# A change to a kernel

A Trainium2 kernel in raw Bass. Each change is traced through the code before it is run; then its result is given, and at the end why.

## The inputs

From the reference program:

~~~python
kernel_name = 'mk_audio_tower_d4_tok_audfeat1024_r4_0fc6c4'
~~~

The reference program's inputs, by name, type and shape:

~~~text
x: float32 [32, 375, 80]
L0_tok_W1: float32 [640, 256]
L0_tok_b1: float32 [256]
L0_tok_W2: float32 [256, 256]
L0_tok_b2: float32 [256]
L0_tok_gamma: float32 [256]
L0_tok_beta: float32 [256]
L0_attn_ln_g: float32 [256]
L0_attn_ln_b: float32 [256]
L0_attn_w_qkv: float32 [768, 256]
L0_attn_b_qkv: float32 [768]
L0_attn_w_ent: float32 [1, 256]
L0_attn_b_ent: float32 [1]
L0_attn_w_out: float32 [256, 256]
L0_attn_b_out: float32 [256]
L0_ffn_weight_int8: int8 [256, 256]
L0_ffn_weight_scale: float32 [256, 1]
L0_ffn_bias: float32 [256]
L1_attn_Wqkv: float32 [256, 768]
L1_attn_bqkv: float32 [768]
L1_attn_Wproj: float32 [256, 256]
L1_attn_bproj: float32 [256]
L1_ffn_w_freq_real: float32 [256, 256]
L1_ffn_w_freq_imag: float32 [256, 256]
L1_ffn_bias: float32 [256]
L2_attn_w_attn: float32 [256, 768]
L2_attn_w_proj: float32 [256, 256]
L2_attn_lambda_q1: float32 [8]
L2_attn_lambda_q2: float32 [8]
L2_attn_lambda_k1: float32 [8]
L2_attn_lambda_k2: float32 [8]
L2_attn_gamma: float32 [16]
L2_ffn_Wr: float32 [256, 8]
L2_ffn_W1: float32 [8, 256, 1024]
L2_ffn_W2: float32 [8, 1024, 256]
L3_attn_W_in: float32 [256, 1024]
L3_attn_conv_w: float32 [512, 4]
L3_attn_conv_b: float32 [512]
L3_attn_W_x: float32 [512, 48]
L3_attn_W_dt: float32 [16, 512]
L3_attn_b_dt: float32 [512]
L3_attn_A_log: float32 [512, 16]
L3_attn_D: float32 [512]
L3_attn_W_out: float32 [512, 256]
L3_attn_gamma: float32 [256]
L3_attn_beta: float32 [256]
L3_ffn_gw1: float32 [64, 256]
L3_ffn_gb1: float32 [64]
L3_ffn_gw2: float32 [8, 64]
L3_ffn_gb2: float32 [8]
L3_ffn_qWm: float32 [256, 256]
L3_ffn_qU: float32 [8, 256, 16]
L3_ffn_qS: float32 [8, 16]
L3_ffn_qV: float32 [8, 16, 256]
L3_ffn_qb: float32 [256]
L3_ffn_kWm: float32 [256, 256]
L3_ffn_kU: float32 [8, 256, 16]
L3_ffn_kS: float32 [8, 16]
L3_ffn_kV: float32 [8, 16, 256]
L3_ffn_kb: float32 [256]
L3_ffn_vWm: float32 [256, 256]
L3_ffn_vU: float32 [8, 256, 16]
L3_ffn_vS: float32 [8, 16]
L3_ffn_vV: float32 [8, 16, 256]
L3_ffn_vb: float32 [256]
L3_ffn_oWm: float32 [256, 256]
L3_ffn_oU: float32 [8, 256, 16]
L3_ffn_oS: float32 [8, 16]
L3_ffn_oV: float32 [8, 16, 256]
L3_ffn_ob: float32 [256]
~~~

## The kernel

This version passes the check below. Parts that the changes do not touch are left out, as marked.

~~~python
import math
from contextlib import ExitStack
import numpy as np
import concourse.bass as bass
from concourse import mybir
F32 = mybir.dt.float32
BF16 = mybir.dt.bfloat16
I8 = mybir.dt.int8
I32 = mybir.dt.int32
U32 = mybir.dt.uint32
ACT = mybir.ActivationFunctionType
ALU = mybir.AluOpType
AX = mybir.AxisListType
P = 128
# ... lines 15 to 17 left out
T = 93
# ... lines 19 to 22 left out
GT = GU * T
HEADS, HD = 16, 16
MASKED = -1.0e30
ROUND = 1.5 * 2.0 ** 23
class Chain:
    def __init__(self, eng, sem, base=0):
        self.eng, self.sem, self.base = eng, sem, base
    def link(self, ins):
        self.base = self.base + 1
        ins.then_inc(self.sem, 1)
        self.eng.wait_ge(self.sem, self.base)
class Scope:
# ... lines 35 to 43 left out
    def sb(self, name, shape, dt=F32):
        return self.stack.enter_context(self.nc.sbuf_tensor(f"{self.name}_{name}", shape, dt))
    def ps(self, name, shape, dt=F32):
        return self.stack.enter_context(self.nc.psum_tensor(f"{self.name}_{name}", shape, dt))
    def sem(self, name):
        self.semaphores.append(self.nc.alloc_semaphore(f"{self.name}_{name}"))
        return self.semaphores[-1]
def constants(nc, top, shared):
    shared["ident"] = ident = top.sb("ident", [P, P])
    shared["ident16"] = ident16 = top.sb("ident16", [P, P], BF16)
# ... lines 54 to 56 left out
    shared["sent"] = nc.dram_tensor("moe_sent", (TILES * ROWS, D), F32, kind="Internal").ap()
    with Scope(nc, "const") as s:
        filled = s.sem("filled")
        with nc.Block() as block:
            @block.gpsimd
            def _(pool):
# ... lines 63 to 66 left out
                pool.affine_select(out=ident[:, :], in_=ident[:, :], compare_op=ALU.not_equal, fill=1.0, base=0,
                                   pattern=[[-1, P]], channel_multiplier=1).then_inc(filled, 1)
            @block.vector
            def _(dve):
                dve.wait_ge(filled, 4)
                dve.tensor_copy(ident16[:, :], ident[:, :]).then_inc(filled, 1)
                dve.wait_ge(filled, 5)
def tokenizer(nc, shared, dram):
# ... lines 75 to 77 left out
    rows = [P, P, BLOCK - 2 * P]
    with Scope(nc, "tok") as s:
# ... lines 80 to 106 left out
        with nc.Block() as block:
            @block.sync
            def _(sync):
                for half in range(2):
                    for c in range(3):
                        sync.dma_start(w1[0:rows[c], half, c, :],
                                       dram["tok_W1"][half, c * P:c * P + rows[c], :]).then_inc(w_loaded, 16)
# ... lines 114 to 117 left out
            def _(act):
                for part in range(4):
                    for c in range(3):
                        act.dma_start(frames[0:rows[c], c, 8 * part:8 * part + 8, :],
                                      dram["frames"][c * P:c * P + rows[c], 8 * part:8 * part + 8, :]
                                      ).then_inc(frames_loaded[part], 16)
# ... lines 124 to 140 left out
            def _(pe):
                pe.wait_ge(w_loaded, 7 * 16)
                def layers(g):
                    for m in range(DC):
                        pe.wait_ge(first_relu, 2 * g)
                        for n in range(6):
                            half, c = n // 3, n % 3
                            mm = pe.matmul(ps1[:, m, 0:GT], w1[0:rows[c], half, c, m * P:(m + 1) * P],
                                           frames[0:rows[c], c, bass.ds(g * GU, GU), half:half + T],
# ... lines 150 to 158 left out
                for part in range(4):
                    pe.wait_ge(frames_loaded[part], 48)
                    with pe.Fori(0, G // 4) as i:
                        layers(G // 4 * part + i)
# ... lines 163 to 214 left out
def norm_statistics_dve(dve, n, source, eps, first_only=False):
# ... lines 216 to 226 left out
    steps.base = 3
# ... lines 228 to 237 left out
def norm_root_pool(pool, n, minus_half):
    pool.wait_ge(n.spread, 1)
    for part in (slice(0, GU), slice(GU, B)):
        pool.tensor_tensor(n.rstd[0:T, part], n.tmp[0:T, 0, part], minus_half[0:T, part], ALU.pow).then_inc(n.rooted, 1)
# ... lines 242 to 266 left out
                       scale=1.0 if scale is None else scale[:, c:c + 1]).then_inc(n.xT_ready, 1)
class Attention:
    def __init__(self, s, maps, causal, exp_scale):
        self.maps, self.causal, self.exp_scale = maps, causal, exp_scale
        self.width = D // maps
        self.variants = P // 2 // self.width
        self.units = maps // 4
        self.banks_o = maps // HEADS
        self.q_all = s.sb("q_all", [P, DC, B * T])
        self.k_all = s.sb("k_all", [P, DC, B * T])
        self.v = s.sb("v", [P, B, HEADS, HD + 1])
        self.q = s.sb("q", [P, 2, DC, self.variants, T])
        self.k = s.sb("k", [P, 2, DC, T])
        self.only = s.sb("only", [P, self.variants])
        self.sel = s.sb("sel", [P, maps, T], BF16)
        self.negmax = s.sb("negmax", [P, maps])
        self.split_width = 2 * maps if maps == HEADS else 2 * maps + 2
        self.split = s.sb("split", [P, self.split_width], BF16)
        self.merged = causal and 2 * maps + T <= P
        self.maxT = s.sb("maxT", [P, T], BF16)
        self.probs = s.sb("probs", [P, 4, GT])
        self.rden = s.sb("rden", [P, self.banks_o, HEADS])
        self.ctx = s.sb("ctx", [P, 2, D])
# ... lines 290 to 295 stand in the diff
        self.ps_t = s.ps("scoresT", [P, 2, 512])
        self.ps_o = s.ps("outputs", [P, 2, 512])
        self.ps_g = s.ps("general", [P, 2, 512])
        self.const_ready = s.sem("att_const")
        self.q_done = s.sem("q_done")
        self.k_done = s.sem("k_done")
        self.v_done = s.sem("v_done")
        self.q_ready = s.sem("q_ready")
        self.k_ready = s.sem("k_ready")
        self.v_ready = s.sem("v_ready")
        self.v_gated = None
        self.ranks_ready = None
# ... lines 308 to 313 stand in the diff
        self.scoredT = s.sem("scoredT")
        self.probs_ready = s.sem("probs_ready")
        self.weighed = s.sem("weighed")
        self.outputs_read = s.sem("outputs_read")
        self.ctx_ready = s.sem("ctx_ready")
        self.ctx_turned = s.sem("ctx_turned")
        self.ctxT_ready = s.sem("ctxT_ready")
        self.out_done = s.sem("out_done")
        self.added = s.sem("added")
        self.biased = s.sem("biased")
        self.half_split = s.sem("half_split")
        self.step = s.sem("att_step")
    def place(self, w):
        pair, half = w // 2, w % 2
        pairs = self.units // 2 // DC
        return pair // pairs, half, pair % pairs * 4
    def first_map(self, w):
        c, half, v = self.place(w)
        return (2 * c + half) * self.variants + v
def over_utterances(eng, body):
    body(0, 0, True, False)
    with eng.Fori(0, B // 2 - 1) as i:
        for j in range(2):
            body(2 * i + j + 1, 1 - j, False, False)
    body(B - 1, 1, False, True)
def attention_constants_pool(pool, a):
    pool.memset(a.sel[:, :, :], 0.0).then_inc(a.const_ready, 1)
    pool.memset(a.v[:, :, :, HD:HD + 1], 1.0).then_inc(a.const_ready, 1)
    pool.memset(a.maxT[:, :], 0.0).then_inc(a.const_ready, 1)
    pool.memset(a.split[:, :], 0.0).then_inc(a.const_ready, 1)
    pool.wait_ge(a.const_ready, 4)
    for part in range(2):
        pool.affine_select(out=a.sel[:, :, :], in_=a.sel[:, :, :], compare_op=ALU.not_equal, fill=1.0,
                           base=-part * a.maps, pattern=[[-1, a.maps], [0, T]],
                           channel_multiplier=1).then_inc(a.const_ready, 1)
        pool.wait_ge(a.const_ready, 5 + part)
    if a.causal:
        masks = [(a.mask_q[:, :, :], -1, 0, [0, 4])]
        if a.merged:
            masks.append((a.maxT[:, :], 1, 2 * a.maps, None))
        else:
            masks.append((a.mask_k[:, :, :], 1, 0, [0, 4]))
        for m, _, first, _ in masks:
            if not first:
                pool.memset(m, 0.0).then_inc(a.const_ready, 1)
        pool.wait_ge(a.const_ready, 7 if a.merged else 8)
        for m, sign, first, maps in masks:
            pool.affine_select(out=m, in_=m, compare_op=ALU.is_ge, fill=MASKED, base=sign * first,
                               pattern=([maps] if maps else []) + [[sign, T]], channel_multiplier=-sign
                               ).then_inc(a.const_ready, 1)
        if a.merged:
            pool.affine_select(out=a.sel[:, :, :], in_=a.sel[:, :, :], compare_op=ALU.not_equal, fill=1.0,
                               base=-2 * a.maps, pattern=[[0, a.maps], [-1, T]],
                               channel_multiplier=1).then_inc(a.const_ready, 1)
def attention_constants_dve(dve, a, ident):
# ... lines 369 to 374 stand in the diff
    dve.sem_inc(a.outputs_read, 3 - a.banks_o)
def attention_constants_ready(a):
    return 10 if a.causal else 6
def attention_pool(pool, a, root=None):
    pool.wait_ge(a.step, 1)
    pool.wait_ge(a.q_ready, DC * G)
    pool.wait_ge(a.k_ready, DC * G)
    def cut(b, buf, c):
        pool.wait_ge(a.scoredT, a.units * b + (c + 1) * a.units // DC)
        pool.tensor_tensor(a.q[:, buf, c, :, :],
                           a.q_all[:, c, bass.ds(b * T, T)].unsqueeze(1).broadcast_to([P, a.variants, T]),
# ... lines 386 to 396 left out
    cut(2, 0, 0)
    with pool.Fori(0, B // 2 - 2) as i:
        for j in range(2):
            step(2 * i + j + 1, 1 - j)
    step(B - 3, 1)
    cut(B - 1, 1, 1)
    if root is not None:
        for b in (B - 3, B - 2, B - 1):
            root(b)
def attention_pe(pe, a, ident, ident16, w_out, before_out=None, extra_out=None):
# ... lines 407 to 423 stand in the diff
        pe.wait_ge(a.split_ready, b + 1)
        if not first:
            pe.wait_ge(a.added, b - 1)
        pe.transpose(a.ps_g[0:a.split_width, 0, :].bitcast(BF16)[:, 0:T], a.split[0:T, :],
                     ident16[0:T, 0:T]).then_inc(a.max_turned, 1)
    def scores_t(b, buf, p):
        pe.wait_ge(a.probs_ready, b * a.units + (2 * p + 2))
        masked = a.causal and not a.merged
        if masked:
            for half in range(2):
                pe.matmul(a.ps_t[0:T, half, 0:GT], ident16[:, 0:T], a.mask_k[:, :, :], start=True, stop=False,
                          skip_group_check=True)
        for half in range(2):
            c, _, v = a.place(2 * p + half)
            rows = slice(half * P // 2, (half + 1) * P // 2)
            pe.matmul(a.ps_t[0:T, half, 0:GT], a.k[rows, buf, c, :], a.q[rows, buf, c, v:v + 4, :], start=not masked,
                      stop=False, skip_group_check=True)
        if p == 0:
            pe.wait_ge(a.maxT_ready, b + 1)
        for half in range(2):
            for j in range(4):
                mm = pe.matmul(a.ps_t[0:T, half, j * T:(j + 1) * T], a.sel[:, a.first_map(2 * p + half) + j, :],
                               a.maxT[:, :], start=False, stop=True, skip_group_check=True)
            mm.then_inc(a.scoredT, 1)
    def weigh(b, buf, w):
        if w == 0:
            pe.wait_ge(a.outputs_read, b + 1)
        pe.wait_ge(a.probs_ready, b * a.units + (w + 3))
        for j in range(4):
            m = a.first_map(w) + j
            if a.banks_o == 1:
                h, bank = m, buf
            else:
                h, bank = m // 2, m % 2
            mm = pe.matmul(a.ps_o[0:T, bank, h * (HD + 1):(h + 1) * (HD + 1)], a.probs[0:T, w % 4, j * T:(j + 1) * T],
                           a.v[0:T, b, h, :], start=True, stop=True, skip_group_check=True)
        mm.then_inc(a.weighed, 1)
    def turn_ctx(b, buf, first):
        pe.wait_ge(a.ctx_ready, b + 1)
        if not first:
# ... lines 464 to 466 left out
        for c in range(DC):
            mm = pe.transpose(a.ps_g[:, 1, c * T:(c + 1) * T], a.ctx[0:T, buf, c * P:(c + 1) * P], ident[0:T, 0:T])
        mm.then_inc(a.ctx_turned, 1)
    def project(b, first, last):
        pe.wait_ge(a.ctxT_ready, b + 1)
        if not first:
            pe.wait_ge(a.added, b)
        if not last:
            pe.wait_ge(a.maxT_ready, b + 2)
        if before_out is not None:
            before_out(b)
        for c in range(DC):
            mm = pe.matmul(a.ps_g[0:T, 0, 0:D], a.ctxT[:, c, :], w_out[:, c, :], start=(c == 0),
# ... lines 480 to 483 left out
    def utterance(b, buf, first, last, second=False):
        pairs = a.units // 2
        for p in range(pairs):
            if not last:
                scores(b + 1, 1 - buf, p)
            if p == pairs - 1 and not first:
# ... lines 490 to 494 left out
            if p == pairs - 1 and not first:
                project(b - 1, second, False)
        weigh(b, buf, a.units - 2)
        weigh(b, buf, a.units - 1)
# ... lines 499 to 501 left out
    for p in range(a.units // 2):
# ... lines 503 to 507 left out
def attention_act(act, a, ctx_scale=None, extra=None):
    def ctx_t(b):
        act.wait_ge(a.ctx_turned, b + 1)
        act.wait_ge(a.out_done, b)
        if ctx_scale is None:
            act.activation(a.ctxT[:, :, :], a.ps_g[:, 1, 0:DC * T], ACT.Copy).then_inc(a.ctxT_ready, 1)
        else:
            act.activation(a.ctxT[:, :, :], a.ps_g[:, 1, 0:DC * T], ACT.Copy,
                           scale=ctx_scale).then_inc(a.ctxT_ready, 1)
    def utterance(b, buf, first, last):
        for w in range(a.units):
            n = b * a.units + w
            act.wait_ge(a.scoredT, n + (2 * a.units + 1))
            act.wait_ge(a.weighed, n + 1)
            act.activation(a.probs[0:T, w % 4, :], a.ps_t[0:T, w % 2, 0:GT], ACT.Exp,
                           scale=a.exp_scale).then_inc(a.probs_ready, 1)
            if w == a.units - 3 and not first:
                ctx_t(b - 1)
                if extra is not None:
                    extra(b - 1)
    over_utterances(act, utterance)
    ctx_t(B - 1)
# ... lines 530 to 540 stand in the diff
        dve.wait_ge(a.half_split, b + 1)
        dve.tensor_tensor(a.split[0:T, a.maps:2 * a.maps], a.negmax[0:T, :], a.split[0:T, 0:a.maps],
                          ALU.subtract).then_inc(a.split_ready, 1)
        dve.wait_ge(a.split_ready, b + 1)
    def max_t(b):
        dve.wait_ge(a.max_turned, b + 1)
        dve.wait_ge(a.scoredT, a.units * (b + 2))
        dve.tensor_copy(a.maxT[0:2 * a.maps, :], a.ps_g[0:2 * a.maps, 0, :].bitcast(BF16)[:, 0:T]).then_inc(a.maxT_ready, 1)
    def behind(b, buf, p):
        if p == 0:
            dve.wait_ge(a.weighed, 4 + a.units * (b + 1))
            steps.begin(b)
        if p < len(contexts):
            contexts[p](b, buf)
        if p == len(contexts) - 1:
            steps.end()
        if p == len(contexts) and finish is not None:
            finish(b, buf)
# ... lines 559 to 566 stand in the diff
            split(b + 1)
        if not first:
            add(b - 1)
        if not last:
# ... lines 571 to 578 stand in the diff
    for p in range(a.units // 2):
        behind(B - 1, 1, p)
    add(B - 1)
    if shared is not None:
        measure_dve(dve, shared, B - 1, a.added, B)
class GroupSteps:
    def __init__(self, eng, sem, base, per):
        self.eng, self.sem, self.base, self.per = eng, sem, base, per
    def begin(self, g):
        self.g, self.n = g, 0
        return self
    def link(self, ins):
        self.n += 1
        ins.then_inc(self.sem, 1)
        self.eng.wait_ge(self.sem, self.g * self.per + (self.base + self.n))
    def end(self):
        assert self.n == self.per, (self.n, self.per)
def load_rows(eng, tile, vector, sem, rows=T):
    eng.dma_start(tile, vector.partition_broadcast(rows)).then_inc(sem, 16)
def project_group_pe(pe, a, n, g, last, w_qkv, v_cols, ident):
    pe.wait_ge(n.xT_ready, 2 * g + 2)
    for what, (bank, done, read) in enumerate(((a.ps_s, a.q_done, a.q_ready), (a.ps_t, a.k_done, a.k_ready))):
# ... lines 601 to 608 left out
    for u in range(GU):
        values_free_pe(pe, a, g, u)
        for c in range(DC):
            mm = pe.matmul(a.ps_g[0:T, u % 2, 0:v_cols], n.xT[:, c, u * T:(u + 1) * T],
# ... lines 613 to 619 left out
def queries_keys_act(act, a, g, q_bias, k_bias):
    for kept, bank, done, ready, bias in ((a.q_all, a.ps_s, a.q_done, a.q_ready, q_bias),
                                          (a.k_all, a.ps_t, a.k_done, a.k_ready, k_bias)):
# ... lines 623 to 626 left out
def gated_attention(nc, shared, dram):
    hidden, ident, ident16, minus_half = (shared[k] for k in ("hidden", "ident", "ident16", "minus_half"))
    TEMPERATURE, OUT_SCALE, EPS, EPS2 = 0.1, 0.1, 1e-5, 1e-6
    with Scope(nc, "gattn") as s:
        n = Norm(s, shared["stat"])
        a = Attention(s, HEADS, True, 1.0 / (math.sqrt(HD) * TEMPERATURE))
# ... lines 633 to 646 left out
        with nc.Block() as block:
# ... lines 648 to 684 left out
            def _(pe):
# ... lines 686 to 689 left out
                attention_pe(pe, a, ident, ident16, w_out)
            @block.vector
            def _(dve):
# ... lines 693 to 708 left out
                def group(g, last):
# ... lines 710 to 712 left out
                    for u in range(GU):
                        dve.wait_ge(a.v_done, GU * g + u + 1)
                        steps.link(dve.tensor_tensor(gate[0:T, 0, u:u + 1], a.ps_g[0:T, u % 2, D:D + 1], b_ent[0:T, :],
                                                     ALU.add))
                        dve.tensor_tensor(a.v[0:T, GU * g + u, :, 0:HD],
                                          a.ps_g[0:T, u % 2, 0:D].rearrange("p (h e) -> p h e", h=HEADS),
                                          v_bias[0:T, :].rearrange("p (h e) -> p h e", h=HEADS),
                                          ALU.add).then_inc(a.v_ready, 1)
                    dve.sem_inc(gate_in, 1)
# ... lines 722 to 732 left out
                def context(b, buf):
                    outputs = a.ps_o[0:T, buf, 0:HEADS * (HD + 1)].rearrange("p (h e) -> p h e", h=HEADS)
                    steps.link(dve.reciprocal(a.rden[0:T, 0, :], outputs[:, :, HD]))
                    steps.link(dve.tensor_tensor(a.ctx[0:T, buf, :].rearrange("p (h e) -> p h e", h=HEADS),
                                                 outputs[:, :, 0:HD],
                                                 a.rden[0:T, 0, :].unsqueeze(2).broadcast_to([T, HEADS, HD]), ALU.mult))
                    dve.sem_inc(a.ctx_ready, 1)
                    dve.sem_inc(a.outputs_read, 1)
                contexts = (context,)
                def add(b):
                    dve.wait_ge(a.out_done, b + 1)
                    dve.tensor_tensor(summed[0:T, :], a.ps_g[0:T, 0, 0:D], o_bias[0:T, :], ALU.add).then_inc(a.biased, 1)
# ... lines 745 to 749 left out
def quantised_linear(nc, shared, dram):
    hidden, ident, ident16, minus_half = (shared[k] for k in ("hidden", "ident", "ident16", "minus_half"))
    TE = T + 1
    with Scope(nc, "quant") as s:
# ... lines 754 to 766 left out
        ps_t = s.ps("turned", [P, 512])
        ps_y = s.ps("product", [P, GU, D])
        w_loaded, w_ready, x1_ready, found, most_ready, step, rounded, xq_turned, xqT_ready, multiplied, scaled_ready, added = (
            s.sem(k) for k in ("w_loaded", "w_ready", "x1_ready", "found", "most_ready", "step", "rounded", "xq_turned",
                               "xqT_ready", "multiplied", "scaled_ready", "added"))
        with nc.Block() as block:
# ... lines 773 to 779 left out
            def _(pool):
                pool.memset(most[:, :], 0.0).then_inc(most_ready, 1)
                norm_root_pool(pool, n, minus_half)
                pool.wait_ge(found, 1)
                pool.partition_all_reduce(most[:, 1:2], most[:, 0:1], P, bass.bass_isa.ReduceOp.max).then_inc(most_ready, 1)
            @block.scalar
            def _(act):
                with act.Fori(0, G) as g:
                    act.wait_ge(xq_turned, g + 1)
                    act.wait_ge(multiplied, g)
                    act.activation(xqT[:, :], ps_t[:, :].bitcast(BF16)[:, 0:GU * DC * TE], ACT.Copy).then_inc(xqT_ready, 1)
            @block.tensor
            def _(pe):
                def turn(g):
                    pe.wait_ge(rounded, g + 1)
                    for k in range(GU * DC):
                        mm = pe.transpose(ps_t[:, :].bitcast(BF16)[:, k * TE:k * TE + T],
                                          xq[0:T, k // DC, k % DC * P:(k % DC + 1) * P], ident16[0:T, 0:T])
                    mm.then_inc(xq_turned, 1)
                def group(g, last):
# ... lines 800 to 803 left out
                    for u in range(GU):
                        for c in range(DC):
                            k = DC * u + c
                            mm = pe.matmul(ps_y[0:T, u, :], xqT[:, k * TE:k * TE + T], w[:, c, :], start=(c == 0),
                                           stop=(c == DC - 1), skip_group_check=True)
# ... lines 809 to 813 left out
            def _(dve):
                norm_statistics_dve(dve, n, hidden, 1e-5)
                with dve.Fori(0, G) as g:
# ... lines 817 to 822 left out
                    dve.tensor_reduce(largest[0:T, at], x1[0:T, at, :], AX.X, ALU.max, apply_absolute_value=True).then_inc(step, 1)
# ... lines 824 to 829 left out
                dve.tensor_reduce(most[0:T, 0:1], largest[0:T, :], AX.X, ALU.max).then_inc(found, 1)
# ... lines 831 to 861 left out
def frequency_linear(nc, shared, dram):
    hidden, ident, minus_half = (shared[k] for k in ("hidden", "ident", "minus_half"))
    with Scope(nc, "freq") as s:
# ... lines 865 to 873 left out
        ps_t = s.ps("turned", [P, 2, 512])
# ... lines 875 to 877 left out
        with nc.Block() as block:
# ... lines 879 to 889 left out
            def _(act):
# ... lines 891 to 900 left out
                with act.Fori(0, G) as g:
                    act.wait_ge(y_done, GU * g)
                    norm_group_act(act, n, g, ps_t)
            @block.tensor
            def _(pe):
                pe.wait_ge(w_loaded, 80)
                pe.wait_ge(prepared, 3)
                for k, terms in enumerate((((0, dft[:, 0]), (1, dft[:, 1])), ((1, dft[:, 0]), (0, minus_sin)))):
                    for row in range(DC):
                        if k:
                            pe.wait_ge(fold_ready, row + 1)
                        for t, (part, right) in enumerate(terms):
                            for c in range(DC):
                                mm = pe.matmul(ps_y[:, row, 0:D], w_freq[:, part, c, row * P:(row + 1) * P], right[:, c, :],
# ... lines 915 to 917 left out
                for row in range(DC):
                    for t in range(2):
                        for c in range(DC):
                            mm = pe.matmul(ps_y[:, row, 0:D], folded[:, t, c, row * P:(row + 1) * P], back[:, t, c, :],
# ... lines 922 to 924 left out
                norm_group_pe(pe, n, 0, ps_t, ident)
                def group(g, last):
                    pe.wait_ge(n.xT_ready, 2 * g + 2)
                    for u in range(GU):
                        if u == GU - 1 and not last:
                            norm_group_pe(pe, n, g + 1, ps_t, ident)
# ... lines 931 to 962 left out
def layer1_attention(nc, shared, dram):
    hidden, ident, ident16, minus_half = (shared[k] for k in ("hidden", "ident", "ident16", "minus_half"))
    TP = 96
    qkv = nc.dram_tensor("qkv_rows", (B, 3, TP, D), F32, kind="Internal").ap()
    with Scope(nc, "rattn") as s:
        n = Norm(s, shared["stat"])
        a = Attention(s, HEADS, True, 1.0 / math.sqrt(HD))
        w_qkv = s.sb("w_qkv", [P, DC, 3 * D])
        bias = s.sb("bias", [P, 3 * D])
        rows = s.sb("rows", [P, 2, 3, D])
# ... lines 973 to 980 left out
        def product(u, bank, size):
            return (a.ps_o, a.ps_g)[u % 2][0:T, bank, 0:size]
        with nc.Block() as block:
            @block.sync
            def _(sync):
# ... lines 986 to 989 left out
                def gather(g, j):
# ... lines 991 to 995 left out
                    for u in range(GU):
                        for part in range(3):
                            start = ((g * GU + u) * 3 + part) * (TP * D)
                            sync.dma_start(heads[0:TP, j, u, part, :].rearrange("p (h e) -> p h e", h=HEADS),
                                           bass.AP(qkv.tensor, start, [[HD, TP], [T * HD, HEADS], [1, HD]])
# ... lines 1001 to 1016 left out
            def _(act):
                def turned(kept, done, ready, g):
                    for m in range(DC):
                        act.wait_ge(done, DC * g + (m + 1))
                        act.activation(kept[:, m, bass.ds(g * GT, GT)], a.ps_t[:, m, 0:GT], ACT.Copy).then_inc(ready, 1)
                def group(g, j, last):
                    if g >= 2:
                        turned(a.q_all, a.q_done, a.q_ready, g - 2)
                    if not last:
                        act.wait_ge(y_done, GU * (g + 1))
                        norm_group_act(act, n, g + 1, a.ps_s)
                    if g >= 2:
                        turned(a.k_all, a.k_done, a.k_ready, g - 2)
                norm_group_act(act, n, 0, a.ps_s)
# ... lines 1031 to 1036 left out
            def _(pe):
                def turn(what, done, before, count, g, j):
                    pe.wait_ge(heads_loaded[j], 16 * 3 * GU // 2 * (g - j) + 16 * 3 * GU)
                    for m in range(DC):
                        if before is not None:
                            pe.wait_ge(before, count + m)
                        for u in range(GU):
                            mm = pe.transpose(a.ps_t[:, m, u * T:(u + 1) * T], heads[0:T, j, u, what, m * P:(m + 1) * P],
# ... lines 1045 to 1050 left out
                def group(g, j, last):
                    pe.wait_ge(n.xT_ready, 2 * g + 2)
                    for u in range(GU):
                        if u == GU - 1 and not last:
                            norm_group_pe(pe, n, g + 1, a.ps_s, ident)
# ... lines 1056 to 1067 left out
                norm_group_pe(pe, n, 0, a.ps_s, ident)
# ... lines 1069 to 1075 left out
                attention_pe(pe, a, ident, ident16, w_out)
            @block.vector
            def _(dve):
# ... lines 1079 to 1084 left out
                def values(g, j):
                    dve.wait_ge(heads_loaded[j], 16 * 3 * GU // 2 * (g - j) + 16 * 3 * GU)
                    for u in range(GU):
                        dve.tensor_copy(a.v[0:T, GU * g + u, :, 0:HD],
                                        heads[0:T, j, u, 2, :].rearrange("p (h e) -> p h e", h=HEADS)).then_inc(a.v_ready, 1)
# ... lines 1090 to 1108 left out
                def context(b, buf):
                    outputs = a.ps_o[0:T, buf, 0:HEADS * (HD + 1)].rearrange("p (h e) -> p h e", h=HEADS)
                    steps.link(dve.reciprocal(a.rden[0:T, 0, :], outputs[:, :, HD]))
                    steps.link(dve.tensor_tensor(a.ctx[0:T, buf, :].rearrange("p (h e) -> p h e", h=HEADS),
                                                 outputs[:, :, 0:HD],
                                                 a.rden[0:T, 0, :].unsqueeze(2).broadcast_to([T, HEADS, HD]), ALU.mult))
                    dve.sem_inc(a.ctx_ready, 1)
                    dve.sem_inc(a.outputs_read, 1)
                contexts = (context,)
                def add(b):
                    dve.wait_ge(a.out_done, b + 1)
                    dve.tensor_tensor(summed[0:T, :], a.ps_g[0:T, 0, 0:D], o_bias[0:T, :], ALU.add).then_inc(a.biased, 1)
# ... lines 1121 to 1124 left out
def differential_attention(nc, shared, dram):
    hidden, ident, ident16, minus_half = (shared[k] for k in ("hidden", "ident", "ident16", "minus_half"))
    LAMBDA_INIT, EPS = 0.8 - 0.6 * math.exp(0.0), 1e-5
    MAPS = 2 * HEADS
    with Scope(nc, "dattn") as s:
# ... lines 1130 to 1137 left out
        square = s.sb("square", [P, 3, HEADS])
# ... lines 1139 to 1142 left out
        with nc.Block() as block:
# ... lines 1144 to 1156 left out
            def _(pool):
                norm_root_pool(pool, n, minus_half)
                attention_constants_pool(pool, a)
                def root(b):
                    pool.wait_ge(ms_ready, b + 1)
                    pool.tensor_tensor(square[0:T, 2, :], square[0:T, 1, :], minus_half[0:T, 0:HEADS],
# ... lines 1163 to 1181 left out
            def _(pe):
# ... lines 1183 to 1186 left out
                attention_pe(pe, a, ident, ident16, w_out)
            @block.vector
            def _(dve):
# ... lines 1190 to 1194 left out
                for k in range(2):
                    steps.link(dve.tensor_tensor(lam[0:T, 2 * k, :], lam[0:T, 2 * k, :], lam[0:T, 2 * k + 1, :], ALU.mult))
                    dve.tensor_reduce(lam_s[0:T, k:k + 1], lam[0:T, 2 * k, :], AX.X, ALU.add).then_inc(lam_summed, 1)
# ... lines 1198 to 1202 left out
                def group(g, last):
                    if not last:
                        norm_group_dve(dve, n, g + 1, hidden)
                    for u in range(GU):
                        dve.wait_ge(a.v_done, GU * g + u + 1)
                        dve.tensor_copy(a.v[0:T, GU * g + u, :, 0:HD],
                                        a.ps_g[0:T, u % 2, 0:D].rearrange("p (h e) -> p h e", h=HEADS)).then_inc(a.v_ready, 1)
                over_groups(dve, group)
                steps = GroupSteps(dve, a.step, 5, 6)
                d0, d1 = (diff[0:T, k, :].rearrange("p (h e) -> p h e", h=HEADS) for k in range(2))
                wide = lambda x: x.unsqueeze(2).broadcast_to([T, HEADS, HD])
                def context(b, buf):
                    first, second = (a.ps_o[0:T, k, 0:HEADS * (HD + 1)].rearrange("p (h e) -> p h e", h=HEADS)
                                     for k in range(2))
                    dve.reciprocal(a.rden[0:T, 0, :], first[:, :, HD])
                    steps.link(dve.reciprocal(a.rden[0:T, 1, :], second[:, :, HD]))
                    steps.link(dve.tensor_scalar(a.rden[0:T, 1, :], a.rden[0:T, 1, :], minus_lambda, None, ALU.mult))
                    dve.tensor_tensor(d0, first[:, :, 0:HD], wide(a.rden[0:T, 0, :]), ALU.mult)
                    dve.tensor_tensor(d1, second[:, :, 0:HD], wide(a.rden[0:T, 1, :]), ALU.mult).then_inc(a.outputs_read, 1)
                def difference(b, buf):
# ... lines 1223 to 1225 left out
                    steps.link(dve.tensor_reduce(square[0:T, 0, :], d1, AX.X, ALU.add))
                    steps.link(dve.tensor_scalar(square[0:T, 1, :], square[0:T, 0, :], 1.0 / HD, EPS, ALU.mult, ALU.add))
                    dve.sem_inc(ms_ready, 1)
                contexts = (context, difference)
                def finish(b, buf):
                    dve.wait_ge(rms_ready, b + 1)
                    dve.tensor_tensor(a.ctx[0:T, buf, :].rearrange("p (h e) -> p h e", h=HEADS), d0,
                                      wide(square[0:T, 2, :]), ALU.mult).then_inc(a.ctx_ready, 1)
                def add(b):
                    dve.wait_ge(a.out_done, b + 1)
                    dve.tensor_tensor(hidden[0:T, b, :], a.ps_g[0:T, 0, 0:D], hidden[0:T, b, :], ALU.add).then_inc(a.added, 1)
                dve.wait_ge(a.const_ready, attention_constants_ready(a))
                attention_dve(dve, a, steps, contexts, add, finish, shared)
def choose_two_dve(dve, s, steps, score, score2d, rows, wide_shape, restart, work, chosen):
    top, hit, rank, first = work["top"], work["hit"], work["rank"], work["first"]
    flat = lambda x: x[rows, :, :].rearrange("p b e -> p (b e)")
    left = score
    for k in range(2):
        steps.link(dve.tensor_reduce(top[rows, :], left[rows, :, :], AX.X, ALU.max))
# ... lines 1245 to 1247 left out
        steps.link(dve.scalar_tensor_tensor(first[k][rows, :, :], rank[rows, :, :], 1.0, hit[rows, :, :],
                                            ALU.is_equal, ALU.mult))
        if k == 0:
            steps.link(dve.scalar_tensor_tensor(work["left"][rows, :, :], first[0][rows, :, :], MASKED,
# ... lines 1252 to 1279 left out
def dispatch(nc, shared, dram, w1, w2, slot, share, expert):
# ... lines 1281 to 1283 left out
    with Scope(nc, "route") as s:
# ... lines 1285 to 1304 left out
        sem = {k: s.sem(k) for k in names}
# ... lines 1306 to 1315 left out
        with nc.Block() as block:
# ... lines 1317 to 1330 left out
            def _(pool):
# ... lines 1332 to 1339 left out
                pool.affine_select(out=lower[:, :], in_=lower[:, :], compare_op=ALU.is_ge, fill=0.0, base=-1,
                                   pattern=[[1, T]], channel_multiplier=-1).then_inc(const_ready, 1)
# ... lines 1342 to 1352 left out
            def _(act):
                def high(k):
# ... lines 1355 to 1386 left out
            def _(dve):
                norm_statistics_dve(dve, n, hidden, 1e-5, True)
                norm_group_dve(dve, n, 0, hidden)
                def low(k):
# ... lines 1391 to 1413 left out
                dve.sem_inc(chosen_ready, 1)
# ... lines 1415 to 1457 left out
def expert_tiles(nc, shared, w1, w2, slot, share, expert, back):
# ... lines 1459 to 1461 left out
    with Scope(nc, "tiles") as s:
# ... lines 1463 to 1472 left out
        sem = {k: s.sem(k) for k in names}
# ... lines 1474 to 1487 left out
        with nc.Block() as block:
# ... lines 1489 to 1580 left out
            def _(dve):
                dve.sem_inc(y_copied, 1)
# ... lines 1583 to 1630 left out
def state_space(nc, shared, dram):
    hidden, ident, minus_half = (shared[k] for k in ("hidden", "ident", "minus_half"))
    CH, N, TAPS, RANK = 512, 16, 4, 16
# ... lines 1634 to 1640 left out
    with Scope(nc, "ssm") as s:
# ... lines 1642 to 1682 left out
        sem = {k: s.sem(k) for k in names}
# ... lines 1684 to 1697 left out
        with nc.Block() as block:
            @block.sync
            def _(sync):
# ... lines 1701 to 1712 left out
                def group(g, j, last):
# ... lines 1714 to 1720 left out
                    if not last:
                        sync.wait_ge(dbx_ready, N * (g + 1) + 1)
                        sync.sem_inc(b_free, 1)
# ... lines 1724 to 1727 left out
            def _(pool):
                pool.sem_inc(dbx_ready, 7)
# ... lines 1730 to 1735 left out
                pool.affine_select(out=pick[:, :, :], in_=pick[:, :, :], compare_op=ALU.not_equal, fill=1.0, base=-(RANK + N),
                                   pattern=[[-1, N], [0, P]], channel_multiplier=1).then_inc(const_ready, 1)
# ... lines 1738 to 1759 left out
            def _(act):
# ... lines 1761 to 1765 left out
                def evacuate(g, j, m):
# ... lines 1767 to 1775 left out
                    elif use == "dbc":
# ... lines 1777 to 1780 left out
                        act.sem_inc(dbc_ready, 1)
# ... lines 1782 to 1827 left out
            def _(pe):
# ... lines 1829 to 1838 left out
                def ahead(g, j, k):
# ... lines 1840 to 1869 left out
                    if use == "T1":
                        pe.wait_ge(n.turned, GU * g + GU)
                        pe.sem_inc(misc_done, 1)
# ... lines 1873 to 1904 left out
            def _(dve):
                dve.sem_inc(scanned, 8)
                dve.sem_inc(y_acc, 2)
                dve.sem_inc(hc_ready, 4)
# ... lines 1909 to 1943 left out
                def epilogue(g, j):
                    steps.begin(g)
                    used(dve, group_done, g)
                    for half in range(2):
                        dve.wait_ge(out_done, 2 * g + half + 1)
                        rows = lambda x: x[0:T, 2 * half:2 * half + 2, :].rearrange("p u d -> p (u d)")
                        dve.tensor_tensor(rows(res), ps_y[0:T, 512 * half:512 * half + 512], rows(xns[j]), ALU.add).then_inc(out_taken, 1)
                    for half in range(2):
                        dve.wait_ge(out_taken, 2 * g + half + 1)
# ... lines 1953 to 2021 left out
def expert_attention(nc, shared, dram):
    hidden, ident, ident16, minus_half = (shared[k] for k in ("hidden", "ident", "ident16", "minus_half"))
    E, R, GH = 8, 16, 64
    Q, K, V, O = range(4)
    with Scope(nc, "eattn") as s:
# ... lines 2027 to 2060 left out
        with nc.Block() as block:
# ... lines 2062 to 2095 left out
            def _(act):
                act.wait_ge(w_loaded, 16 * LOADS)
                act.wait_ge(n.turned, B)
                act.activation(pooled[:, :, :], a.ps_s[:, 1, 0:DC * B], ACT.Copy).then_inc(pooled_ready, 1)
# ... lines 2100 to 2124 left out
            def _(pe):
# ... lines 2126 to 2140 left out
                pe.matmul(a.ps_t[0:B, 0, 0:E], gate_h[:, :], gw2[:, :], start=True, stop=True).then_inc(gates_done, 1)
                pe.wait_ge(wide_ready, 1)
                pe.transpose(a.ps_t[:, 1, 0:B], wide[0:B, :, :], ident[0:B, 0:B]).then_inc(gates_done, 1)
# ... lines 2144 to 2187 left out
            def _(dve):
# ... lines 2189 to 2212 left out
                base = steps.base
# ... lines 2214 to 2225 left out
                def context(b, buf):
# ... lines 2227 to 2231 left out
                    dve.sem_inc(a.ctx_ready, 1)
                    dve.sem_inc(a.outputs_read, 1)
                contexts = (context,)
                def add(b):
                    dve.wait_ge(a.out_done, b + 1)
                    dve.tensor_tensor(summed[0:T, :], a.ps_g[0:T, 0, 0:D], o_bias[0:T, :], ALU.add).then_inc(a.biased, 1)
# ... lines 2238 to 2263 left out
        U, V, S = (out[f"L3_ffn_{p}{m}"] for m in "UVS")
# ... lines 2265 to 2287 left out
~~~

## The check

Each version is built for the chip and then run in the instruction-level simulator with its race detector on. The run must end, and the outputs must be finite and agree with the reference within bounds. A version can fail by a data race, a semaphore race, a deadlock, NaN or inf, wrong values, a read of memory that it has not written, or a refusal by the build. The simulator fills memory that was never written with NaN and refuses most reads of bytes that still belong to an earlier tile. The race detector takes semaphore waits and drains, with what follows from them, as order. Queue order serves between TensorE's matmuls and transposes, except in the row-tile case below; on another engine it does not order a compute instruction's write after an earlier compute instruction's read, whatever the distance. It also counts as data races, when nothing orders them, two engines on one PSUM bank and 32-partition quadrant, reads included; two matmuls from different row tiles of one tiling mode into one bank and quadrant; and two Pool instructions in which different Q7 cores both read or both write the same 16 partitions, the cores being counted from each operand's start partition. A wait on an engine's compute instruction covers its earlier compute instructions. Most reads of SBUF or PSUM bytes last written under another tensor's name are refused, padding included.

## Change 1, to the kernel above

~~~diff
--- before.py
+++ after.py
@@ -290,6 +290,7 @@
         self.ctxT = s.sb("ctxT", [P, DC, T])
         if causal:
             self.mask_q = s.sb("mask_q", [P, 4, T], BF16)
+            self.masked = s.sb("masked", [P, 2, 4, T])
             if not self.merged:
                 self.mask_k = s.sb("mask_k", [P, 4, T], BF16)
         self.ps_s = s.ps("scores", [P, 2, 512])
@@ -308,6 +309,7 @@
         self.cut_ready = s.sem("cut_ready")
         self.scored = s.sem("scored")
         self.maxed = s.sem("maxed")
+        self.scores_masked = s.sem("scores_masked")
         self.split_ready = s.sem("split_ready")
         self.max_turned = s.sem("max_turned")
         self.maxT_ready = s.sem("maxT_ready")
@@ -369,6 +371,7 @@
     rows = ident[:, :].rearrange("p (h v e) -> p v h e", h=2, v=a.variants)
     dve.tensor_reduce(a.only[:, :], rows, AX.XY, ALU.add).then_inc(a.step, 1)
     dve.sem_inc(a.maxed, 2)
+    dve.sem_inc(a.scores_masked, 2)
     dve.sem_inc(a.probs_ready, 2)
     dve.sem_inc(a.weighed, 4)
     dve.sem_inc(a.scoredT, 2 * a.units)
@@ -407,17 +410,13 @@
     def scores(b, buf, p):
         if 2 * p % (a.units // DC) == 0:
             pe.wait_ge(a.cut_ready, DC * b + (2 * p * DC // a.units + 1))
-        pe.wait_ge(a.maxed, b * a.units + (2 * p + 2))
-        if a.causal:
-            for half in range(2):
-                pe.matmul(a.ps_s[0:T, half, 0:GT], ident16[:, 0:T], a.mask_q[:, :, :], start=True, stop=False,
-                          skip_group_check=True)
+        pe.wait_ge(a.scores_masked if a.causal else a.maxed, b * a.units + (2 * p + 2))
         for j in range(4):
             for half in range(2):
                 c, _, v = a.place(2 * p + half)
                 rows = slice(half * P // 2, (half + 1) * P // 2)
                 mm = pe.matmul(a.ps_s[0:T, half, j * T:(j + 1) * T], a.q[rows, buf, c, v + j, :], a.k[rows, buf, c, :],
-                               start=not a.causal, stop=True, skip_group_check=True)
+                               start=True, stop=True, skip_group_check=True)
                 if j == 3:
                     mm.then_inc(a.scored, 1)
     def turn_max(b, first):
@@ -530,11 +529,21 @@
     if extra is not None:
         extra(B - 1)
 def attention_dve(dve, a, steps, contexts, add, finish=None, shared=None):
-    def maximum(b, w):
-        dve.wait_ge(a.scored, b * a.units + (w + 1))
-        dve.tensor_reduce(a.negmax[0:T, a.first_map(w):a.first_map(w) + 4],
-                          a.ps_s[0:T, w % 2, 0:GT].rearrange("p (j t) -> p j t", j=4), AX.X, ALU.max,
-                          negate=True).then_inc(a.maxed, 1)
+    def maxima(b, p):
+        for w in (2 * p, 2 * p + 1):
+            dve.wait_ge(a.scored, b * a.units + (w + 1))
+            if a.causal:
+                dve.wait_ge(a.maxed, b * a.units + (w + 1))
+                dve.tensor_tensor(a.masked[0:T, w % 2, :, :], a.ps_s[0:T, w % 2, 0:GT].rearrange("p (j t) -> p j t", j=4),
+                                  a.mask_q[0:T, :, :], ALU.add).then_inc(a.scores_masked, 1)
+        for w in (2 * p, 2 * p + 1):
+            if a.causal:
+                dve.wait_ge(a.scores_masked, b * a.units + (w + 3))
+                found = a.masked[0:T, w % 2, :, :]
+            else:
+                found = a.ps_s[0:T, w % 2, 0:GT].rearrange("p (j t) -> p j t", j=4)
+            dve.tensor_reduce(a.negmax[0:T, a.first_map(w):a.first_map(w) + 4], found, AX.X, ALU.max,
+                              negate=True).then_inc(a.maxed, 1)
     def split(b):
         dve.wait_ge(a.maxed, 2 + (b + 1) * a.units)
         dve.tensor_copy(a.split[0:T, 0:a.maps], a.negmax[0:T, :]).then_inc(a.half_split, 1)
@@ -559,8 +568,7 @@
     def utterance(b, buf, first, last):
         for p in range(a.units // 2):
             if not last:
-                maximum(b + 1, 2 * p)
-                maximum(b + 1, 2 * p + 1)
+                maxima(b + 1, p)
             if not first:
                 behind(b - 1, 1 - buf, p)
         if not last:
@@ -571,8 +579,8 @@
             max_t(b + 1)
         if not first and shared is not None:
             measure_dve(dve, shared, b - 1, a.added, b)
-    for w in range(a.units):
-        maximum(0, w)
+    for p in range(a.units // 2):
+        maxima(0, p)
     split(0)
     max_t(0)
     over_utterances(dve, utterance)
~~~

### Trace

1. Hunks in order.
   - Hunk 1: new SBUF tensor `masked` [P, 2, 4, T] fp32, allocated when `causal`.
   - Hunk 2: new semaphore `scores_masked`.
   - Hunk 3: DVE primes `scores_masked` with 2.
   - Hunk 4: PE `scores` waits on `scores_masked` when causal, drops the two mask matmuls into `ps_s`, and uses `start=True` on every product.
   - Hunk 5: `maximum` becomes `maxima(b, p)`. When causal, two DVE adds go from `ps_s` plus `mask_q` into `masked`, then two reductions go from `masked` into `negmax`.
   - Hunks 6 and 7: the two callers go by pair.

2. Sizes. T = 93. The frames loop takes four parts of 8, so B = 32. `j` runs over 4 blocks, so GT = 4·93 = 372 and each bank holds 1488 bytes of scores. With 16 maps, `units` is 4. With 32 maps it is 8. `masked` is 2·4·93·4 = 2976 bytes per partition. In the gather scope the printed large tensors are `q_all` and `k_all` (23808 each), `v` (34816), `w_qkv`, `bias`, `rows` and others. Many allocations there are left out, so no exact total can be formed. The growth is small.

3. Does the first PE wait pass? `pe.wait_ge(... b * a.units + (2 * p + 2))` at b=0, p=0 needs 2, and `dve.sem_inc(a.scores_masked, 2)` gives 2. At p=1 it needs 4, which is the two adds of pair 0. At b=1, p=0 with 4 units it needs 6, which is 2 plus all four adds of b=0. At b=31, p=1 it needs 128 = 2 + 126, and 126 adds precede that pair. The threshold is exactly "every earlier pair has been added".

4. Is `ps_s` free when PE overwrites it? In the causal form its only reader in `maxima` is the `tensor_tensor` whose `.then_inc(a.scores_masked, 1)` is attached to the engine instruction, so the count marks completion. The reduction now reads `masked`. PE waits for both adds of the previous pair before touching either bank, so moving the wait from `maxed` to `scores_masked` does not expose a reader. The first overwrite follows the projection phase. It is guarded by `cut_ready`, since Pool passed `pool.wait_ge(a.q_ready, DC * G)` before it cut, and `q_ready` counts ACT's reads of the query bank.

5. Could DVE read a bank that PE still writes? For w=0 DVE waits for `scored` 1, set by the j=3 matmul of half 0. PE may still be writing half 1, but that output is bank 1, while the add reads `ps_s[0:T, 0]`. For w=1 the wait is 2, set by the last matmul of half 1. The Trainium skill's tensor engine page states that matmuls start and end in program order. The next write to bank 0 needs both adds. No bank × quadrant overlap follows.

6. Do row tiles meet in one bank now that the full-height mask matmuls are gone? Half 0 uses rows 0–63 and bank 0. Half 1 uses rows 64–127 and bank 1. All four products into one bank share a row tile, and the next pair is held by `scores_masked`. This closes.

7. Does `start=True` for each j destroy its neighbours? The Trainium skill's PSUM page states that the flag clears the written bits of the whole 2 KiB bank in the written quadrants, and leaves the data. The product of j=1 clears the bits of columns 0–92, yet nothing accumulates there later: each block is one matmul with K=64 and `stop=True`. Each writes its own 93 columns, and together they cover 0–371, exactly what the add reads.

8. Is the old `start=False` left anywhere? The diff replaces `start=not a.causal` with `start=True` for both kinds, so no product accumulates onto stale scores. `scores_t` keeps its own masks: `mask_k` when not merged, and the extra rows of `maxT` with `sel` when merged.

9. Read after write on `masked`. The add of w raises `scores_masked` to 2 + b·units + w + 1. The reduction waits for `b * a.units + (w + 3)`, the same number. For b=0, w=0 both are 3; for w=1 both are 4. The 2 of the prime cannot meet 3 alone. All increments are DVE's, in order. The same-engine hazard named by the vector page is therefore covered by a semaphore.

10. Write after read on `masked`. Slot w % 2 was last read by the reduction of w−2. `maxed` after that reduction is 2 + b·units + (w−2) + 1 = b·units + w + 1, precisely the wait before the add. At w=0, b=0 it is 1 and w=1 needs 2, both met by the prime. At w=2 it is 3, reached by the reduction of w=0. At b=1, w=0 it is 5, reached by the reduction of w=2 in b=0. This closes, wrapping across utterances included.

11. Can these waits lock? In pair p the adds wait only for reductions issued in pair p−1 and for `scored` of both halves. PE issues both halves in one `scores` call, with nothing between them that needs this pair's reductions. The reductions follow both adds in program order. PE is released earlier than before, as an add precedes its reduction. No cycle appears.

12. `negmax` and `split`. `split(b)` waits `maxed` ≥ 2 + (b+1)·units, which all reductions of b reach. The next utterance's reductions overwrite `negmax` only after `split` has ended with `dve.wait_ge(a.split_ready, b + 1)`. With 32 maps, `first_map` still covers 32 columns over 8 values of w. The callers iterate p over `units // 2`, and 2p, 2p+1 reach every w.

13. Who orders Pool's `mask_q` before DVE's first read? The differential block prints `dve.wait_ge(a.const_ready, attention_constants_ready(a))`, 10 when causal. Counting: 4 memsets, 2 selects, then either 1 memset + 2 selects + 1 select (merged) or 2 + 2. Both end at 10. In the gated and gather blocks the matching lines, and their Pool call order, are left out. Where the constants precede `attention_pool` on Pool, as the differential block shows them next to the norm root, `cut_ready` comes from a later Pool instruction, PE waits for it, and DVE waits for `scored`. DVE also writes `split` and `maxT`, which Pool memsets, so that order is already needed.

14. Operand legality. The add has one PSUM input (fp32), one SBUF input (bf16) and an fp32 SBUF output, all on partitions 0–92 with shape [93, 4, 93]. The Trainium skill's PSUM page allows VectorE one tensor input from PSUM, and this has one. There is a single SBUF tensor input, so the two-quadrant hang cannot apply. The reduction reads [93, 4, 93] and writes [93, 4]. Mixed fp32 and bf16 inputs already appear in `split`.

15. Values. The old mask product was `ident16[:, 0:T]` transposed times `mask_q`, which yields `mask_q[t, j, t']` on partition t for t below 93. The add takes `mask_q[0:T]`, the same elements in the same j, t' order. Zero leaves a score unchanged, and the bf16 value near −1e30 swamps a score, so the maximum over permitted keys is the same up to rounding. Everything read in `masked` was written by the add under that name.

16. Non-causal use. `masked` and `mask_q` are never touched, PE waits on `maxed`, and the reduction increments it as before. The extra prime of `scores_masked` has no waiter there.

17. Weighing. The riskiest access is the add into `masked[0:T, w % 2]` over the slot still being reduced; `dve.wait_ge(a.maxed, b * a.units + (w + 1))` closes it. The early release of `ps_s` is closed by the increment on the add itself. What remains is the unprintable space total and the unseen constant waits in two blocks. The forecast is that the version passes.

Verdict before the run: it passes the check (chance of passing: 90 in 100).

### Result

The version passed the check. It also gave the right result on a Trainium2 chip.

## Why change 1 passed

A near version failed with a data race:

~~~text
RaceCondition: Single-core race (core 0)
WRITE(gattn_masked) without proper synchronization with prior op READ(gattn_masked) which is DVE instruction #257, but this WRITE is only synchronized with DVE instructions through #256.
Prior Instruction I-1872 : DVE TensorReduce wait:S[gattn_scores_masked]>=3 out=[dt.float32@gattn_negmax_set:[[16, 93], [1, 4]]] in=[dt.float32@gattn_masked_set:[[744, 93], [93, 4], [1, 93]]] op=AluOpType.max axis=AxisListType.X negate=True  update:S[gattn_maxed]++1
[cut]
~~~

From that version to this one (the hunks that bear on the fault; 7 others are left out):

~~~diff
--- before.py
+++ after.py
@@ -519,4 +534,5 @@
             dve.wait_ge(a.scored, b * a.units + (w + 1))
             if a.causal:
+                dve.wait_ge(a.maxed, b * a.units + (w + 1))
                 dve.tensor_tensor(a.masked[0:T, w % 2, :, :], a.ps_s[0:T, w % 2, 0:GT].rearrange("p (j t) -> p j t", j=4),
                                   a.mask_q[0:T, :, :], ALU.add).then_inc(a.scores_masked, 1)
~~~

The riskiest access is the add that reuses slot `w % 2` of `masked` while the reduction of w−2 may still read it. The passing version has `dve.wait_ge(a.maxed, b * a.units + (w + 1))` before the add. That value counts the prime of 2 plus every reduction through w−2: for b=0, w=2 it is 3, reached by the reduction of w=0.

The near version lacks this line. Its message names the reader: a TensorReduce of `gattn_masked` waiting for `gattn_scores_masked` at 3, which is b=0, w=0. The writer is unnamed; likely it is the add of w=2. PE's next pair needs `scores_masked` at 4, so `scored` likely carries DVE order only through the add of w=1 (#256), and the reduction is #257, matching "only synchronized with DVE instructions through #256".

The deciding rule is the check's: on an engine other than TensorE, queue order does not order a compute instruction's write after an earlier compute instruction's read. Seven other hunks differ too and are not printed; the listing sets them aside as not bearing on the fault. The early release of `ps_s` is safe because its causal reader is the add that increments `scores_masked`. The near version's behaviour on a chip: not run.

The trace in hindsight. The forecast was right. Step 10 decided it, and its counts 1, 2, 3 and 5 recount correctly, as do step 9's 3 and 4. Step 4 is false for `layer1_attention`: "`q_ready` counts ACT's reads of the query bank". There `turned` reads `a.ps_t`, while `ps_s` holds the norm's transposes. ACT's earlier instructions are still covered by that wait. Step 11's "PE is released earlier than before" is a guess, with no timing behind it. Steps 13 and 17 rest on left-out constant waits and name two blocks; the expert block's wait and construction are also left out. Step 2's space total stayed open. The pass settles the build's space and the constant ordering as the simulator judges them; this version also ran correctly on the chip.

To carry over. When a PSUM read is replaced by a copy into a two-slot SBUF buffer on VectorE, check separately that the new write waits for the last read of its slot. The producer's handshake may reach only the copy, not the later reduction.
